# Transformer stack with two attentions, hierarchical attention, feed-forward and routed experts

A Trainium2 kernel in raw Bass, and a series of changes to it. Each change is traced through the code, then its result is given.

The kernel runs four batches through a first attention with a feed-forward branch, a hierarchical attention, a second attention and eight routed experts. TensorE writes all products and transposes into eight PSUM banks. `product_plan` fixes the order in which each bank, or pair of banks, is used, and a `filled` and a `drained` semaphore per place order TensorE against ScalarE and VectorE. Row maxima of the scores are taken partly before the first attention's loop and partly beside it, and all before the second attention's loop, negated into `m_hi` and `m_lo`, and carried by SP's DMAs to the score operands. Pool computes the inverse roots and the coarse sums, and the experts of one batch run beside the next batch.

## The inputs

The reference program's inputs, by name, type and shape:

~~~text
L0_attn_x: float32 [4, 512, 128]
L0_attn_Wq: float32 [128, 128]
L0_attn_Wk: float32 [128, 128]
L0_attn_Wv: float32 [128, 128]
L0_attn_Wo: float32 [128, 128]
L0_attn_bo: float32 [128]
L0_ffn_w_gate: int32 [384, 128]
L0_ffn_w_up: int32 [384, 128]
L0_ffn_w_down: int32 [128, 384]
L1_attn_w_qkv: float32 [3072, 128]
L1_attn_w_out: float32 [128, 1024]
L1_attn_b_out: float32 [128]
L1_ffn_g1: float32 [128]
L1_ffn_g2: float32 [128]
L1_ffn_w_down: float32 [128, 64]
L1_ffn_wq: float32 [64, 64]
L1_ffn_wk: float32 [64, 64]
L1_ffn_wv: float32 [64, 64]
L1_ffn_w_up: float32 [64, 128]
L1_ffn_router_w: float32 [128, 8]
L1_ffn_w1: float32 [8, 128, 256]
L1_ffn_w2: float32 [8, 256, 128]
L1_ffn_w3: float32 [8, 128, 256]
~~~

## The kernel

This version passes the check below. Parts that the changes do not touch are left out, as marked.

~~~python
from contextlib import ExitStack
import concourse.bass as bass
from concourse import mybir
import numpy as np
F32 = mybir.dt.float32
BF16 = mybir.dt.bfloat16
I32 = mybir.dt.int32
U32 = mybir.dt.uint32
ALU = mybir.AluOpType
ACT = mybir.ActivationFunctionType
AX = mybir.AxisListType
P = 128
BATCH, N, D = 4, 512, 128
T = N // P
H = 16
HD0, HD1, HDH = 8, 4, 64
HIDDEN = 384
FC0 = HIDDEN // P
EXPERTS, F = 8, 256
FC1 = F // P
BLOCK = 16
LEVELS = 4
LN_EPS, RMS_EPS, H_EPS = 1e-5, 1e-5, 1e-8
W_SCALE = 1.0 / 127.0
NEG = -1e30
R, C = 2, H // 2
G, GH = 4, 4
SLOT = 64
MROW = 48
Q_PARTS = (0, 1, 2, 0, 1, 0)
K_PARTS = (0, 0, 0, 1, 1, 2)
XT = T + 2
UNITS = G * XT // 2
SOFT = GH * T
P_RING = 6
L0_AT = 5
OT_AT = 6
MT_AT = 3
LAG = 3
MAXIMA = G * SOFT
AHEAD, BESIDE_FROM = (2 * SOFT, MAXIMA), (0, 0)
MAX_FROM = 4
MAX1_FROM = 2
BANK, PLACES = 4, 12
def sharing(place):
    return [BANK + 2 * place, BANK + 2 * place + 1] if place < BANK else [(place - BANK) // 2]
ST_BANKS, O_T_BANKS, O_BANK = (0, 1, 2), ((3, 3), (3, 5)), 6
def smax_bank(a, n):
    early, late = (((0, 1, 2), (4, 5)), ((2, 3), ()))[a]
    banks = early if n < AHEAD[a] else late
    return banks[n % len(banks)]
def mt_bank(a, g):
    return (3 if g < 1 else 7, 3 if g < 2 else 7)[a]
SPREAD_BANK, HOUT_BANK = 7, 4
NORM0_AT = 34
ENDINGS = {1: ("asum",)}
for _t in range(T):
    ENDINGS.update({4 + 6 * _t: ("spread", _t, 0), 6 + 6 * _t: ("spread", _t, 1), 9 + 6 * _t: ("hout", _t)})
def pieces_at(u):
    g = u // 3 + 1
    if g >= G:
        return []
    return projections(g)[4 * (u % 3):4 * (u % 3 + 1)]
def projections(g):
    if g == 0:
        return [("hqk", 0, cc, side, 0) for cc in range(2) for side in range(2)] + \
            [("hv", 0, tp) for tp in range(T // 2)] + \
            [("hqk", 0, cc, side, 1) for cc in range(2) for side in range(2)] + [("hv", 0, XT // 2 - 1)]
    return [("hqk", g, cc, side, ext) for cc in range(2) for side in range(2) for ext in range(2)] + \
        [("hv", g, tp) for tp in range(XT // 2)]
def in_turn(pieces, steps):
    order = []
    for k in range(max(len(pieces), len(steps))):
        order += [("piece", p) for p in pieces[k:k + 1]] + [("step", n) for n in steps[k:k + 1]]
    return order
def maximum_beside(a, n):
    k = n - BESIDE_FROM[a] + AHEAD[a]
    return [k] if AHEAD[a] <= k < MAXIMA else []
def last_turn(a):
    return BESIDE_FROM[a] + MAXIMA - AHEAD[a] + MT_AT - 1
def maxima_at(u):
    if u < MAX1_FROM:
        return [], []
    lo, hi = [(u + k - MAX1_FROM) * AHEAD[1] // (UNITS - MAX1_FROM) for k in range(2)]
    return list(range(lo, (lo + hi) // 2)), list(range((lo + hi) // 2, hi))
def beside_places():
    def hidden(e, fc):
        return [("hidden", e, fc, k) for k in range(2)]
    def output(e, tiles=range(T)):
        return [("output", e, t) for t in tiles]
    def both(e):
        return hidden(e, 0) + output(e - 1, (0, 1)) + hidden(e, 1) + output(e - 1, (2, 3))
# ... lines 93 to 107 left out
BESIDE = beside_places()
EXPERT_ORDER = [item for items in BESIDE.values() for item in items]
def product_plan():
    plans = {}
    state = {}
    def begin(section):
        state.update(plan={}, uses=[0] * PLACES, signals=[0] * PLACES, order=[])
        plans[section] = (state["plan"], state["uses"], state["signals"])
    def use(place, *key, signalled=True):
        order = state["order"]
        since = order[len(order) - order[::-1].index(place):] if place in order else order
        shared = {o: state["uses"][o] for o in sharing(place) if o in since or place not in order}
        state["uses"][place] += 1
        state["signals"][place] += signalled
        order.append(place)
        state["plan"][key] = (place, state["uses"][place], state["signals"][place], shared)
    def expert(kind, e, *piece):
        if kind == "hidden" and piece[1] == 0:
            use(1 + piece[0] if e < MAX_FROM else 2, "ehid", e, piece[0])
        if kind == "output" and piece[0] == 0:
            use(BANK + 6 + e % 2, "ey", e)
    def beside(on, place):
        for item in BESIDE.get(place, []) if on else []:
            expert(*item)
    def maxima(a, n):
        g, i = divmod(n, SOFT)
        use(BANK + smax_bank(a, n), "smax", a, g, i)
        if g and i == MT_AT:
            use(BANK + mt_bank(a, g - 1), "mT", a, g - 1)
    def attention(a):
        for n in range(MAXIMA + LAG):
            g, i = divmod(n, SOFT)
            if g < G:
                use(BANK + ST_BANKS[n % len(ST_BANKS)], "st", a, g, i)
            if i == LAG and g < G:
                use(BANK + O_T_BANKS[a][g % 2], "oT", a, g, signalled=False)
            for k in maximum_beside(a, n):
                maxima(a, k)
            if n == last_turn(a):
                use(BANK + mt_bank(a, G - 1), "mT", a, G - 1)
            if g and i == OT_AT:
                use(BANK + O_BANK, "o", a, g - 1)
            if a == 1 and n in ENDINGS:
                ending(*ENDINGS[n])
        use(BANK + O_BANK, "o", a, G - 1)
    def ending(kind, *piece):
        if kind != "hout":
            use(BANK + SPREAD_BANK, kind, *piece)
        elif piece[0] == 0:
            use(BANK + HOUT_BANK, "hout")
    def junction(b, n):
        if n:
            use(BANK + 2, "xnT")
        if b:
            use(BANK + O_BANK, "aoT", 1)
        if n:
            use(0, "rope", 0)
        if b:
            use(BANK + 4, "up1")
        if n:
            use(BANK + 3, "v0")
# ... lines 169 to 225 left out
PLANS = product_plan()
class Batch:
    def __init__(self, section, reg, ahead):
        self.section, self.reg, self.ahead = section, reg, ahead
    def count(self, per_batch, k):
        k += per_batch * self.ahead
        return k if self.section != "body" else self.reg * per_batch + k
    def plan_count(self, kind, place, k):
        first, body = PLANS["first"][kind][place], PLANS["body"][kind][place]
        if self.section == "first":
            return k
        if self.section == "last":
            return first + (BATCH - 1) * body + k
        return self.reg * body + (first + k)
RINGS = {"hqk", "hv"}
def ring_before(plan):
    reader = {"hqk": "act", "hv": "act"}
    last, found = {}, {}
    for key, (pair, *_) in plan.items():
        before = last.get(pair)
        found[key] = before is not None and reader.get(key[0], 0) == reader.get(before[0], 1)
        last[pair] = key
    return found
LAST_KIND = {section: ring_before(plan[0]) for section, plan in PLANS.items()}
def build(nc, dram, out):
    ctx = ExitStack()
    with ctx:
        def sb(name, shape, dt=F32):
            return ctx.enter_context(nc.sbuf_tensor(name, shape, dt))
        psum = ctx.enter_context(nc.psum_tensor("psum", [P, 8, N], F32))
        primed = []
        def sem(name, per_batch=0, prime=False):
            s = ctx.enter_context(nc.semaphore(name))
            if prime:
                primed.append(s)
            return s, per_batch, int(prime)
# ... lines 262 to 364 left out
        def nth(s, b, k):
            assert k + s[2] > 0
            return s[0], b.count(s[1], k + s[2])
        def fill(b, *key):
            place, _, signal, _ = PLANS[b.section][0][key]
            return filled[place][0], b.plan_count(2, place, signal + 1)
        def drain(b, *key):
            place, use, _, _ = PLANS[b.section][0][key]
            return drained[place][0], b.plan_count(1, place, use + 1)
        def room(b, *key):
            place, use, _, shared = PLANS[b.section][0][key]
            held = 2 if key[0] in RINGS and use > 1 and LAST_KIND[b.section][key] else 1
            return [(place, use - held)] + list(shared.items())
        def ends(b, *key):
            return filled[PLANS[b.section][0][key][0]][0], 1
        def frees(b, *key):
            return drained[PLANS[b.section][0][key][0]][0], 1
        def bank(b, *key):
            place, use, _, _ = PLANS[b.section][0][key]
            if place >= BANK:
                return place - BANK
            return 2 * place + (use % 2 if key[0] in RINGS else 0)
# ... lines 387 to 402 left out
        def beside(moe, place, do):
            for item in BESIDE.get(place, []) if moe else []:
                do(moe, *item)
        def apart(dve, at):
            dve.memset(scratch[:, at:at + 1], 0.0)
        block = ctx.enter_context(nc.Block())
        @block.sync
        def _(sp):
# ... lines 411 to 444 left out
            def load_x(b):
                sp.dma_start(x_sb[:, :, :], x_v[bass.ds(b.count(1, 0), 1), :, :, :].rearrange("a p t d -> (a p) t d"))\
                    .then_inc(x_in[0], 16)
            def stacks(b, a):
                sp.wait_ge(*nth(pv_done, b, a * MAXIMA))
                stack(b, a)
            def rows(b, a):
                for g in range(G):
                    maxima_rows(b, a, g)
            def store(b, last_expert):
                sp.wait_ge(*last_expert)
                sp.dma_start(out_v[bass.ds(b.count(1, 0), 1), :, :, :].rearrange("a p t d -> (a p) t d"),
                             x1[:, :, :]).then_inc(out_done[0], 16)
            def head(b, moe):
                stacks(b, 0)
                rows(b, 0)
                if moe:
                    store(moe, drain(moe, "ey", EXPERTS - 1))
                stacks(b, 1)
            def rest(b, after):
                if after:
                    sp.wait_ge(*nth(base_done, b, 1))
                    load_x(after)
                rows(b, 1)
            load_x(Batch("first", 0, 0))
            sp.wait_ge(setup_dve[0], SETUP_DVE)
            sp.wait_ge(setup_pool[0], SETUP_POOL)
            batches(sp, rest, lambda b, after: None, head, lambda b: store(b, drain(b, "ey", EXPERTS - 1)))
            sp.wait_ge(out_done[0], 16 * BATCH + out_done[2])
        @block.gpsimd
        def _(pool):
# ... lines 476 to 481 left out
            for k, sign in enumerate((-1, 1)):
                pool.affine_select(out=hidden[:, k, :], in_=hidden[:, k, :], compare_op=ALU.is_ge, fill=NEG,
                                   base=0, pattern=[[sign, P]], channel_multiplier=-sign)\
                    .then_inc(setup_pool[0], 1)
            pool.wait_ge(in_first[0], 16 * len(FIRST))
            def inverse_root(b, i, done, k, src, eps):
                pool.tensor_tensor(var_eps[i][:, :], src, w["eps"][:, eps, :], ALU.add).then_inc(done[0], 1)
                pool.wait_ge(*nth(done, b, 2 * k + 1))
                pool.tensor_tensor(rstd[i][:, :], var_eps[i][:, :], w["neg_half"][:, :], ALU.pow)\
                    .then_inc(done[0], 1)
            def norm0(b):
                pool.wait_ge(*nth(stats0_done, b, 2 * T))
                inverse_root(b, 0, rstd0_done, 0, mv[0][:, :, 1], 0)
                pool.wait_ge(*nth(xn_done, b, T))
                pool.tensor_tensor(x_sb[:, :, :], x_sb[:, :, :],
                                   w["bo"][:, :].unsqueeze(1).to_broadcast([P, T, D]), ALU.add)\
                    .then_inc(xb_done[0], 1)
            def head(b, moe):
                pool.wait_ge(*nth(stats1_done, b, 2 * T))
                inverse_root(b, 1, rstd_done, 0, mv[1][:, :, 1], 0)
                pool.wait_ge(*nth(ss_done, b, T))
                inverse_root(b, 1, rstd_done, 1, rms[:, :], 1)
                pool.wait_ge(in_rest[0], 16 * len(REST))
                pool.wait_ge(*drain(b, "xn1T"))
                pool.wait_ge(*nth(hpv_done, b, 0))
                src, at, width = xn1T[:, :], 0, N // 2
                for level in range(1, LEVELS + 1):
                    pair = src.rearrange("p (n two) -> p n two", two=2)
                    if level > 1:
                        pool.wait_ge(*nth(coarse_done, b, level - 1))
                    pool.tensor_tensor(sums[:, at:at + width], pair[:, :, 0], pair[:, :, 1], ALU.add)\
                        .then_inc(coarse_done[0], 1)
                    src, at, width = sums[:, at:at + width], at + width, width // 2
                pool.wait_ge(*nth(coarse_done, b, LEVELS))
                at, to = 0, 0
                for level in range(1, LEVELS + 1):
                    width = N >> level
                    halves = sums[:, at:at + width].rearrange("p (k two i) -> p k two i", two=2, i=BLOCK)
                    half = width // 2
                    for kind, (odd, power) in enumerate(((1, level), (0, level), (0, 0))):
                        scale = w["halves"][:, power:power + 1].unsqueeze(2)\
# ... lines 523 to 540 left out
            def junction(b, after):
# ... lines 542 to 547 left out
                pool.wait_ge(*drain(b, "hout"))
                pool.tensor_tensor(x1[:, :, :], x1[:, :, :], x2[:, :, :], ALU.add).then_inc(acc_done[0], 1)
            batches(pool, rest, junction, head, lambda b: None)
        def take_y(act, b, g):
            act.wait_ge(*nth(hpv_done, b, 3 * (g + 1)))
            for cc in range(2):
                ins = act.activation(wide[:, 2 * g + cc, :], psum[:, bank(b, "hy", g) + cc, :], ACT.Copy)
            ins.then_inc(*frees(b, "hy", g))
        @block.scalar
        def _(act):
# ... lines 558 to 560 left out
            for name in REST:
                act.dma_start(w[name][:], dram[name]).then_inc(in_rest[0], 16)
            act.wait_ge(in_first[0], 16 * len(FIRST))
            act.wait_ge(setup_pool[0], SETUP_POOL)
            def split(b, k, src, side):
                act.wait_ge(*nth(rot_done, b, k + 1))
                if k < 2:
                    act.wait_ge(*nth(stack_in[1], b, 0))
                else:
                    act.wait_ge(*nth(stack_in[0], b, 16 * STACK_DMAS[0]))
                act.activation(parts[:, side, 0, :], src, ACT.Copy).then_inc(hi_done[0], 1)
            def split_rest(b, k, src, side):
                act.wait_ge(*nth(rem_done, b, k + 1))
                act.activation(parts[:, side, 1, :], src, ACT.Copy).then_inc(mid_done[0], 1)
            def attention(b, a):
                for g in range(G):
                    for i in range(SOFT):
                        n = (a * G + g) * SOFT + i
                        width = N - (i % T) * P
                        act.wait_ge(*fill(b, "st", a, g, i))
                        act.wait_ge(*nth(pv_done, b, max(n - P_RING + 1, 0)))
                        act.activation(probs[:, n % P_RING, 0:width], psum[:, bank(b, "st", a, g, i), 0:width],
                                       ACT.Exp, scale=(1.0 / HD0, 1.0 / HD1 ** 0.5)[a])\
                            .then_inc(*frees(b, "st", a, g, i))
                        if i == LAG and g:
                            output(b, a, g - 1)
                output(b, a, G - 1)
            def take_ao(b, a):
                act.wait_ge(*fill(b, "aoT", a))
                act.activation(aoT[:, :], psum[:, bank(b, "aoT", a), :], ACT.Copy).then_inc(*frees(b, "aoT", a))
            def output(b, a, g):
                act.wait_ge(*nth(pv_done, b, (a * G + g + 1) * SOFT))
                if g:
                    act.wait_ge(*fill(b, "o", a, g - 1))
                act.activation(o_sb[:, :], psum[:, bank(b, "oT", a, g), :], ACT.Copy).then_inc(*frees(b, "oT", a, g))
            def expert(b, kind, e, *piece):
                if kind == "output" or piece[1] == 0:
# ... lines 598 to 606 left out
            def junction(b, after):
                if after:
                    act.wait_ge(*fill(after, "xnT"))
                    act.activation(xnT[:, :], psum[:, bank(after, "xnT"), :], ACT.Copy)\
                        .then_inc(*frees(after, "xnT"))
                if b:
                    take_ao(b, 1)
                if after:
                    act.wait_ge(*fill(after, "v0"))
                    act.activation(v_aug[:, :, :, 0:HD0],
                                   psum[:, bank(after, "v0"), :].rearrange("p (t h d) -> p t h d", t=T, h=H),
                                   ACT.Copy).then_inc(*frees(after, "v0"))
                    split(after, 0, rot[:, 0, :], 0)
                if b:
                    act.wait_ge(*fill(b, "tT"))
                    act.activation(hT[:, :], psum[:, bank(b, "tT"), :], ACT.Copy, scale=w["g2"][:, 0:1])\
                        .then_inc(*frees(b, "tT"))
                if after:
                    split_rest(after, 0, rot[:, 0, :], 0)
                    split(after, 1, rot[:, 2, :], 1)
                    split_rest(after, 1, rot[:, 2, :], 1)
                if b:
                    act.wait_ge(*nth(route_done, b, ROUTE_SUB))
                    act.activation(route[:, 1, :, :], route[:, 0, :, :], ACT.Exp).then_inc(route_exp[0], 1)
            def head(b, moe):
                beside(moe, "start", expert)
                beside(moe, "gate", expert)
                for f in range(FC0):
                    act.wait_ge(*fill(b, "ffn", f))
                    if f >= 2:
                        act.wait_ge(*drain(b, "ffn", f - 2))
                    act.activation(silu[f % 2], psum[:, bank(b, "ffn", f), :], ACT.Silu, scale=W_SCALE)\
                        .then_inc(silu_done[0], 1)
                beside(moe, "ffn", expert)
                for n in range(AHEAD[0]):
                    beside(moe, ("max", n), expert)
                attention(b, 0)
                take_ao(b, 0)
                beside(moe, "out0", expert)
                beside(moe, "norm1", expert)
                act.wait_ge(*fill(b, "xn1T"))
                act.activation(xn1T[:, :], psum[:, bank(b, "xn1T"), :], ACT.Copy).then_inc(*frees(b, "xn1T"))
                beside(moe, "xn1T", expert)
                beside(moe, "square", expert)
                act.wait_ge(in_rest[0], 16 * len(REST))
                act.wait_ge(*fill(b, "hT"))
                act.activation(h1T[:, :], psum[:, bank(b, "hT"), :], ACT.Copy, scale=w["g1"][:, 0:1])\
                    .then_inc(*frees(b, "hT"))
                beside(moe, "hT", expert)
                act.wait_ge(*fill(b, "c"))
                act.activation(cT[:, :], psum[0:64, bank(b, "c"), :], ACT.Copy).then_inc(*frees(b, "c"))
                split(b, 2, rot[:, 0, :], 0)
                split_rest(b, 2, rot[:, 0, :], 0)
                act.wait_ge(*fill(b, "v1"))
                act.activation(v_aug[:, :, :, 0:HD1],
                               psum[:, bank(b, "v1"), 0:T * 64].rearrange("p (t h d) -> p t h d", t=T, h=H),
                               ACT.Copy).then_inc(*frees(b, "v1"))
            def rest(b, after):
                def take(key):
# ... lines 666 to 671 left out
                    if key[0] == "hqk":
                        _, _, cc, side, ext = key
                        n0, n = (0, N) if ext == 0 else (N, 2 * P)
                        act.activation((qT, kT)[side][g % 2][:, cc, n0:n0 + n], psum[:, bank(b, *key), 0:n],
                                       ACT.Copy).then_inc(*frees(b, *key))
                        return
                    tp = key[2]
                    if tp == 0 and g >= 2:
                        act.wait_ge(*nth(hpv_done, b, 3 * (g - 1)))
                    act.activation(v_h[:, g % 2, 2 * tp:2 * tp + 2, :],
                                   psum[:, bank(b, *key), :].rearrange("p (t n) -> p t n", t=2),
                                   ACT.Copy).then_inc(*frees(b, *key))
                for key in projections(0):
                    take(key)
# ... lines 686 to 697 left out
            def last(b):
                for item in EXPERT_ORDER:
                    expert(b, *item)
            batches(act, rest, junction, head, last)
        def wide_of(s):
            return s.unsqueeze(2).to_broadcast([P, T, EXPERTS])
        def chain(dve, b, done):
            steps = [done]
            def link(ins, wait=True):
                steps[0] += 1
                ins.then_inc(route_done[0], 1)
                if wait:
                    dve.wait_ge(*nth(route_done, b, steps[0]))
            return link, steps
        def router_start(dve, b):
            link, steps = chain(dve, b, 0)
            dve.wait_ge(*fill(b, "logit"))
            dve.tensor_copy(logit[:, :, :], psum[:, bank(b, "logit"), 0:T * EXPERTS].rearrange(
                "p (t e) -> p t e", t=T)).then_inc(*frees(b, "logit"))
            dve.wait_ge(*drain(b, "logit"))
            apart(dve, 4)
# ... lines 719 to 722 left out
        def router_end(dve, b):
# ... lines 724 to 729 left out
            for k in range(2):
                link(dve.tensor_tensor(route[:, 2 + k, :, :], numbers, wide_of(top_f[:, :, k]), ALU.is_equal))
            link(dve.tensor_tensor(route[:, 2, :, :], route[:, 2, :, :], route[:, 3, :, :], ALU.add))
            dve.wait_ge(*nth(route_exp, b, 1))
            link(dve.tensor_reduce(route_s[:, 0, :], route[:, 1, :, :], AX.X, ALU.add))
            link(dve.reciprocal(route_s[:, 1, :], route_s[:, 0, :]))
            link(dve.tensor_tensor(route[:, 4, :, :], route[:, 1, :, :], wide_of(route_s[:, 1, :]), ALU.mult))
            link(dve.tensor_tensor(route[:, 4, :, :], route[:, 4, :, :], route[:, 2, :, :], ALU.mult))
            link(dve.tensor_reduce(route_s[:, 2, :], route[:, 4, :, :], AX.X, ALU.add))
            link(dve.reciprocal(route_s[:, 3, :], route_s[:, 2, :]))
            link(dve.tensor_tensor(route[:, 5, :, :], route[:, 4, :, :], wide_of(route_s[:, 3, :]), ALU.mult))
            assert steps[0] == ROUTE_STEPS, steps[0]
        def add_expert(dve, b, e):
            dve.wait_ge(*fill(b, "ey", e))
            if e == 0:
                dve.wait_ge(*nth(acc_done, b, 1))
            else:
                dve.wait_ge(*drain(b, "ey", e - 1))
            for t in range(T):
                ins = dve.scalar_tensor_tensor(out=x1[:, t, :], in0=psum[:, bank(b, "ey", e), t * P:(t + 1) * P],
                                               scalar=route[:, 5, t, e:e + 1], in1=x1[:, t, :],
                                               op0=ALU.mult, op1=ALU.add)
            ins.then_inc(*frees(b, "ey", e))
        @block.vector
        def _(dve):
            dve.memset(zeros[:, :], 0.0).then_inc(setup_dve[0], 1)
            dve.memset(ks[:, :, :], 1.0).then_inc(setup_dve[0], 1)
            for k, s in enumerate(primed):
                dve.memset(scratch[:, 8 + k:9 + k], 0.0).then_inc(s, 1)
            dve.wait_ge(in_first[0], 16 * len(FIRST))
            dve.tensor_copy(ident_b[:, :], w["ident"][:, :]).then_inc(setup_dve[0], 1)
            for name in ("gate", "up", "down"):
                dve.tensor_copy(w_f[name][:, :], w_int[name]).then_inc(setup_dve[0], 1)
            dve.wait_ge(setup_pool[0], SETUP_POOL)
            def norm_stats(b, k, src):
                done = (stats0_done, stats1_done)[k]
                for t in range(T):
                    dve.bn_stats(stats[k][:, t, :], src[:, t, :]).then_inc(done[0], 1)
                dve.wait_ge(*nth(done, b, T))
                apart(dve, k)
                for t in range(T):
                    dve.bn_aggr(mv[k][:, t, :], stats[k][:, t, :]).then_inc(done[0], 1)
            def norm(b, k, src, dst, done):
                for t in range(T):
                    dve.tensor_scalar(dst[:, t, :], src[:, t, :], mv[k][:, t, 0:1], rstd[k][:, t:t + 1],
                                      ALU.subtract, ALU.mult).then_inc(done[0], 1)
            def norm0(b):
                dve.wait_ge(*nth(rstd0_done, b, 2))
                norm(b, 0, x_sb, xn, xn_done)
            def stats0(b):
                dve.wait_ge(*nth(x_in, b, 16))
                norm_stats(b, 0, x_sb)
            def square_sums(b, k, src):
                apart(dve, 2 + k)
                for t in range(T):
                    dve.tensor_tensor_reduce(ao[:, t, :], src[:, t, :], src[:, t, :], 1.0 / D, 0.0,
                                             ALU.mult, ALU.add, rms[:, t:t + 1]).then_inc(ss_done[0], 1)
            def rms_norm(b, k, src):
                dve.wait_ge(*nth(rstd_done, b, 2 * k))
                for t in range(T):
                    dve.tensor_scalar(ao[:, t, :], src[:, t, :], rstd[1][:, t:t + 1], None, ALU.mult)\
                        .then_inc(h_done[0], 1)
            def rotate(b, k, i, table, side):
# ... lines 793 to 796 left out
                dve.tensor_tensor(rot[:, i + 1, :], psum[:, bank(b, *key) + 1, :], w[table][:, 1, :], ALU.mult)\
                    .then_inc(*frees(b, *key))
                dve.wait_ge(*drain(b, *key))
                dve.tensor_tensor(rot[:, i, :], rot[:, i, :], rot[:, i + 1, :], ALU.add).then_inc(rot_done[0], 1)
            def split(b, k, i, side):
                dve.wait_ge(*nth(hi_done, b, k + 1))
# ... lines 803 to 807 left out
            def row_maxima(b, a, g, i):
                t = i % T
                width = (t + 1) * P
                s = psum[:, bank(b, "smax", a, g, i), 0:width]
                dve.wait_ge(*fill(b, "smax", a, g, i))
                dve.tensor_reduce(maxima[:, g % 2, i:i + 1], s, AX.X, ALU.max)\
                    .then_inc(*frees(b, "smax", a, g, i))
            def negate_maxima(b, a, g):
                src = psum[0:SOFT, bank(b, "mT", a, g), 0:P]
                dve.wait_ge(*fill(b, "mT", a, g))
                if g >= 2:
                    dve.wait_ge(*nth(m_in[g - 2], b, M_DMAS * 16 * (a + 1)))
                dve.tensor_scalar(m_hi[:, g % 2, :], src, -1.0, None, ALU.mult).then_inc(m_hi_done[0], 1)
                dve.wait_ge(*nth(m_hi_done, b, a * G + g + 1))
                dve.scalar_tensor_tensor(out=m_lo[:, g % 2, :], in0=src, scalar=-1.0, in1=m_hi[:, g % 2, :],
                                         op0=ALU.mult, op1=ALU.subtract).then_inc(*frees(b, "mT", a, g))
            def normalise(b, a, g):
                hd = (HD0, HD1)[a]
                o = psum[:, bank(b, "o", a, g), :].rearrange("p (t j d) -> p t j d", t=T, j=GH)
                dve.wait_ge(*fill(b, "o", a, g))
                dve.reciprocal(o_rc[:, g % 2, :, :], o[:, :, :, HD0]).then_inc(orc_done[0], 1)
                dve.wait_ge(*nth(orc_done, b, a * G + g + 1))
                dve.tensor_tensor(
                    ao[:, :, 0:H * hd].rearrange("p t (h d) -> p t h d", d=hd)[:, :, g * GH:(g + 1) * GH, :],
                    o[:, :, :, 0:hd], o_rc[:, g % 2, :, :].unsqueeze(3).to_broadcast([P, T, GH, hd]), ALU.mult)\
                    .then_inc(*frees(b, "o", a, g))
            def maxima_step(b, a, n):
                g, i = divmod(n, SOFT)
                row_maxima(b, a, g, i)
                if g and i == MT_AT:
                    negate_maxima(b, a, g - 1)
            def attention(b, a, after):
                for n in range(MAXIMA):
                    g, i = divmod(n, SOFT)
                    for k in maximum_beside(a, n):
                        maxima_step(b, a, k)
                    if n == last_turn(a):
                        negate_maxima(b, a, G - 1)
                    if g and i == OT_AT:
                        normalise(b, a, g - 1)
                    if after and n == NORM0_AT:
                        stats0(after)
                    if after and n == NORM0_AT + 8:
                        norm0(after)
                    if a == 1 and n in ENDINGS:
                        ending(b, *ENDINGS[n])
                normalise(b, a, G - 1)
            def widen(b, t):
                dve.tensor_copy(rc_wide[:, t % 2, :, :],
                                a_rc[:, 1, t, :].unsqueeze(2).to_broadcast([P, H, HDH]))\
                    .then_inc(wide_rc[0], 1)
            def ending(b, kind, *piece):
                if kind == "asum":
                    dve.wait_ge(*fill(b, "asum"))
                    dve.scalar_tensor_tensor(
                        out=a_rc[:, 0, :, :], in0=psum[:, bank(b, "asum"), 0:T * H].rearrange(
                            "p (t h) -> p t h", t=T), scalar=H_EPS, in1=a_sum[:, 0:T, :],
                        op0=ALU.add, op1=ALU.add).then_inc(*frees(b, "asum"))
                    dve.wait_ge(*drain(b, "asum"))
                    dve.reciprocal(a_rc[:, 1, :, :], a_rc[:, 0, :, :]).then_inc(arc_done[0], 1)
                    dve.wait_ge(*nth(arc_done, b, 1))
                    widen(b, 0)
                    widen(b, 1)
                elif kind == "spread":
                    t, half = piece
                    y = wide[:, 4 * half:4 * half + 4, t * P:(t + 1) * P]
                    if t == 0 and half == 0:
                        dve.wait_ge(*drain(b, "hy", G - 1))
                    dve.wait_ge(*fill(b, "spread", t, half))
                    dve.tensor_tensor(y, psum[:, bank(b, "spread", t, half), :].rearrange("p (c n) -> p c n", c=4),
                                      y, ALU.mult).then_inc(*frees(b, "spread", t, half))
                    if half == 1 and t + 2 < T:
                        widen(b, t + 2)
                elif piece[0] == T - 1:
                    dve.wait_ge(*nth(base_done, b, 1))
                    dve.wait_ge(*fill(b, "hout"))
                    dve.tensor_tensor(x1[:, :, :], psum[:, bank(b, "hout"), :].rearrange("p (t d) -> p t d", t=T),
                                      x1[:, :, :], ALU.add).then_inc(*frees(b, "hout"))
            def expert(b, kind, e, *piece):
                if kind == "output":
# ... lines 888 to 894 left out
                dve.tensor_tensor(wide[:, 2 * (e % 2) + fc, :], psum[:, bank(b, "ehid", e, fc) + 1, :],
                                  esilu[fc], ALU.mult).then_inc(*frees(b, "ehid", e, fc))
            def junction(b, after):
                if not b:
                    stats0(after)
                    norm0(after)
                if b:
                    dve.wait_ge(*fill(b, "up1"))
                    dve.tensor_tensor(x2[:, :, :], psum[:, bank(b, "up1"), :].rearrange("p (t d) -> p t d", t=T),
                                      xn1[:, :, :], ALU.add).then_inc(*frees(b, "up1"))
                    dve.wait_ge(*drain(b, "up1"))
                    square_sums(b, 1, x2)
# ... lines 907 to 916 left out
            def head(b, moe):
# ... lines 918 to 921 left out
                for f in range(FC0):
                    dve.wait_ge(*nth(silu_done, b, f + 1))
                    dve.scalar_tensor_tensor(out=wide[:, L0_AT + f, :], in0=psum[:, bank(b, "ffn", f) + 1, :],
                                             scalar=W_SCALE * W_SCALE, in1=silu[f % 2],
                                             op0=ALU.mult, op1=ALU.mult).then_inc(*frees(b, "ffn", f))
                beside(moe, "ffn", expert)
                for n in range(AHEAD[0]):
# ... lines 929 to 933 left out
                dve.tensor_tensor(x_sb[:, :, :], psum[:, bank(b, "out0"), :].rearrange("p (t d) -> p t d", t=T),
                                  x_sb[:, :, :], ALU.add).then_inc(*frees(b, "out0"))
                dve.wait_ge(*drain(b, "out0"))
                norm_stats(b, 1, x_sb)
# ... lines 938 to 949 left out
            def rest(b, after):
                def extract(u):
# ... lines 952 to 956 left out
                    for q in range(4):
                        rows = slice(32 * q, 32 * q + 32)
                        ins = dve.tensor_tensor(
                            s32[rows, u % 2, :, :], pair[rows, :, rows],
                            w["band"][rows, kind, :].unsqueeze(1).to_broadcast([32, 2 * GH, 32]), ALU.add)
                    ins.then_inc(*frees(b, "hs", u))
                    dve.wait_ge(*drain(b, "hs", u))
                    dve.tensor_reduce(hmx[:, u % 2, :], s32[:, u % 2, :, :], AX.X, ALU.max)\
# ... lines 965 to 989 left out
            def last(b):
                for n, item in enumerate(EXPERT_ORDER):
                    if n == len(BESIDE["start"]):
                        router_end(dve, b)
                    expert(b, *item)
            batches(dve, rest, junction, head, last)
        @block.tensor
        def _(pe):
# ... lines 998 to 1022 left out
            def turn_maxima(b, a, g):
                k = product(b, "mT", a, g)
                pe.wait_ge(*drain(b, "smax", a, g, SOFT - 1))
                pe.transpose(psum[0:SOFT, k, 0:P], maxima[:, g % 2, :], ident).then_inc(*ends(b, "mT", a, g))
            def scores_k(b, a, g, i):
                j, kb = i // T, i % T
# ... lines 1029 to 1044 left out
            def turn_output(b, a, g):
                k = product(b, "o", a, g)
                pe.wait_ge(*drain(b, "oT", a, g))
                for t in range(T):
                    ins = pe.transpose(psum[:, k, t * P:(t + 1) * P], o_sb[:, t * P:(t + 1) * P], ident)
                ins.then_inc(*ends(b, "o", a, g))
            def ending(b, kind, *piece):
                if kind == "asum":
                    k = product(b, "asum")
                    pe.wait_ge(*nth(hsum_done, b, UNITS))
                    for t in range(T):
                        to = psum[:, k, t * H:(t + 1) * H]
                        for i in range(2):
                            ins = pe.matmul(to, w["scatter"][:, i, t * P:(t + 1) * P], a_sum[:, T + i, :],
                                            start=(t == 0 and i == 0), stop=(i == 1), skip_group_check=True)
                    ins.then_inc(*ends(b, "asum"))
                elif kind == "spread":
                    t, half = piece
                    k = product(b, "spread", t, half)
                    pe.wait_ge(*nth(wide_rc, b, t + 1))
                    for c in range(4):
                        h = 2 * (4 * half + c)
                        ins = pe.transpose(psum[:, k, c * P:(c + 1) * P],
                                           rc_wide[:, t % 2, h:h + 2, :].rearrange("p h d -> p (h d)"), ident)
                    ins.then_inc(*ends(b, "spread", t, half))
                else:
                    t = piece[0]
                    k = bank(b, "hout")
                    if t == 0:
                        product(b, "hout")
                    pe.wait_ge(*drain(b, "spread", t, 1))
                    for c in range(8):
                        ins = pe.matmul(psum[:, k, t * P:(t + 1) * P], wide[:, c, t * P:(t + 1) * P],
                                        w["out"][:, c, :], start=(t == 0 and c == 0), stop=(c == 7),
                                        skip_group_check=True)
                    if t == T - 1:
                        ins.then_inc(*ends(b, "hout"))
            def maxima_step(b, a, n):
                g, i = divmod(n, SOFT)
                if n == 0:
                    pe.wait_ge(*nth(stack_in[a], b, 16 * STACK_DMAS[a]))
                scores_q(b, a, g, i)
                if g and i == MT_AT:
                    turn_maxima(b, a, g - 1)
            def attention(b, a):
                for n in range(MAXIMA + LAG):
                    g, i = divmod(n, SOFT)
                    if g < G:
                        scores_k(b, a, g, i)
                    if i == LAG and g < G:
                        product(b, "oT", a, g)
                    if n >= LAG:
                        weigh(b, a, *divmod(n - LAG, SOFT))
                    for k in maximum_beside(a, n):
                        maxima_step(b, a, k)
                    if n == last_turn(a):
                        turn_maxima(b, a, G - 1)
                    if g and i == OT_AT:
                        turn_output(b, a, g - 1)
                    if a == 1 and n in ENDINGS:
                        ending(b, *ENDINGS[n])
                turn_output(b, a, G - 1)
            def turn_ao(b, a):
                k = product(b, "aoT", a)
                pe.wait_ge(*drain(b, "o", a, G - 1))
                for t in range(T):
                    ins = pe.transpose(psum[:, k, t * P:(t + 1) * P], ao[:, t, :], ident)
                ins.then_inc(*ends(b, "aoT", a))
            def expert(b, kind, e, *piece):
# ... lines 1114 to 1134 left out
                if t == T - 1:
                    ins.then_inc(*ends(b, "ey", e))
            pe.wait_ge(in_first[0], 16 * len(FIRST))
            pe.wait_ge(setup_pool[0], SETUP_POOL)
            pe.wait_ge(setup_dve[0], SETUP_DVE)
            def rope(b, k):
                bk = product(b, "rope", k)
                for swap in range(2):
                    ins = pe.matmul(psum[:, bk + swap, :], w["qk0"][:, 2 * k + swap, :], xnT[:, :],
                                    start=True, stop=True)
                ins.then_inc(*ends(b, "rope", k))
# ... lines 1146 to 1175 left out
            def head(b, moe):
# ... lines 1177 to 1202 left out
                beside(moe, "norm1", expert)
                pe.wait_ge(in_rest[0], 16 * len(REST))
                turn4(b, ("xn1T",), xn1, xn1_done, 0)
                beside(moe, "xn1T", expert)
# ... lines 1207 to 1306 left out
            def last(b):
                for item in EXPERT_ORDER:
                    expert(b, *item)
# ... lines 1310 to 1313 left out
M_DMAS = 2 * R
STACK_DMAS = (2 * 6 * R + R, 2 * 6 * R + R + 2 * R)
COARSE_STEPS = LEVELS * 4
ROUTE_SUB = T + 1
ROUTE_STEPS = 2 * T + 12
SETUP_DVE = 2 + 4
SETUP_POOL = 7
RESIDENT = {
# ... lines 1322 to 1328 left out
FIRST = ["qk0", "ident", "v0", "gate", "up", "rope0", "o0", "down", "bo", "neg_half", "eps"]
REST = [k for k in RESIDENT if k not in FIRST]
def head_order(hd):
    r, d, c = np.meshgrid(np.arange(R), np.arange(hd), np.arange(C), indexing="ij")
    return ((R * c + r) * hd + d).reshape(-1)
def rope_table(hd):
    inv = (1.0 / 10000.0 ** (np.arange(0, hd, 2, dtype=np.float32) / np.float32(hd))).astype(np.float32)
    ang = (np.arange(N, dtype=np.float32)[:, None] * inv[None, :]).astype(np.float32)
    d = head_order(hd) % hd
    sign = np.where(d % 2 == 0, -1.0, 1.0)[:, None]
    return np.stack([np.cos(ang).T[d // 2], np.sin(ang).T[d // 2] * sign], 1).astype(np.float32)
def constants():
# ... lines 1341 to 1345 left out
    c["halves"] = np.tile((0.5 ** np.arange(LEVELS + 1)).astype(np.float32), (P, 1))
# ... lines 1347 to 1359 left out
    c["numbers"] = np.tile(np.arange(EXPERTS, dtype=np.float32), (P, 1))
    return c
def swapped(order):
    return order ^ 1
def kernel(**inputs):
# ... lines 1365 to 1368 left out
    def chunks(m):
        return m.reshape(-1, P, m.shape[1]).transpose(1, 0, 2)
# ... lines 1371 to 1391 left out
    for name, v in arrays.items():
        v = np.ascontiguousarray(v)
        sent[f"in_{name}"] = v
        dram[name] = nc.dram_tensor(f"in_{name}", v.shape, mybir.dt.from_np(v.dtype), kind="ExternalInput").ap()
    out = nc.dram_tensor("out", (BATCH, N, D), F32, kind="ExternalOutput").ap()
# ... lines 1397 to 1399 left out
~~~

## The check

Each version is built for the chip and then run in the instruction-level simulator with its race detector on. The run must end, and the outputs must be finite and agree with the reference within bounds. A version can fail by a data race (a PSUM bank conflict among them), a semaphore race, a deadlock, NaN or inf, wrong values, a read of memory that it has not written, or a refusal by the build. The simulator fills memory that was never written with NaN and refuses most reads of bytes that still belong to an earlier tile.

## Change 1, to the kernel above

~~~diff
--- before.py
+++ after.py
@@ -501,7 +501,6 @@
                 inverse_root(b, 1, rstd_done, 0, mv[1][:, :, 1], 0)
                 pool.wait_ge(*nth(ss_done, b, T))
                 inverse_root(b, 1, rstd_done, 1, rms[:, :], 1)
-                pool.wait_ge(in_rest[0], 16 * len(REST))
                 pool.wait_ge(*drain(b, "xn1T"))
                 pool.wait_ge(*nth(hpv_done, b, 0))
                 src, at, width = xn1T[:, :], 0, N // 2
@@ -638,7 +637,7 @@
                     act.activation(silu[f % 2], psum[:, bank(b, "ffn", f), :], ACT.Silu, scale=W_SCALE)\
                         .then_inc(silu_done[0], 1)
                 beside(moe, "ffn", expert)
-                for n in range(AHEAD[0]):
+                for n in range(G * SOFT):
                     beside(moe, ("max", n), expert)
                 attention(b, 0)
                 take_ao(b, 0)
@@ -753,9 +752,12 @@
         @block.vector
         def _(dve):
             dve.memset(zeros[:, :], 0.0).then_inc(setup_dve[0], 1)
-            dve.memset(ks[:, :, :], 1.0).then_inc(setup_dve[0], 1)
+            dve.memset(ks[:, :, :], 0.0).then_inc(setup_dve[0], 1)
             for k, s in enumerate(primed):
                 dve.memset(scratch[:, 8 + k:9 + k], 0.0).then_inc(s, 1)
+            dve.wait_ge(setup_dve[0], 2)
+            for r in range(R):
+                dve.memset(ks[SLOT * r + 32:SLOT * (r + 1), :, :], 1.0).then_inc(setup_dve[0], 1)
             dve.wait_ge(in_first[0], 16 * len(FIRST))
             dve.tensor_copy(ident_b[:, :], w["ident"][:, :]).then_inc(setup_dve[0], 1)
             for name in ("gate", "up", "down"):
~~~

The change drops the Pool wait on `in_rest` in `head`, lengthens ScalarE's `("max", n)` loop, and fills `ks` by a zero memset plus `R` memsets of ones. Two things are to be checked: whether `drain(b, "xn1T")` orders the `REST` loads before Pool reads `w["halves"]`, and whether every wait for `SETUP_DVE` on `setup_dve` still protects what its engine reads next.

TensorE's `head` has `pe.wait_ge(in_rest[0], 16 * len(REST))` in front of `turn4(b, ("xn1T",), xn1, xn1_done, 0)`. ScalarE's copy into `xn1T` waits for `fill(b, "xn1T")`, and its `frees(b, "xn1T")` is what Pool's `drain(b, "xn1T")` counts. `halves` is not in `FIRST`, so it is among those loads, and of the entries of `w`, `inverse_root` reads only `eps` and `neg_half`, which are in `FIRST`. The loads are ordered before Pool through TensorE and ScalarE.

`setup_dve` now gets eight increments: `zeros`, three on `ks`, `ident_b`, `gate`, `up`, `down`. The sixth is `gate`, so `SETUP_DVE` covers `ks` for SP, and `ident_b` and `gate` for TensorE.

The `up` and `down` copies stand before `stats0` in VectorE's queue, which is strict FIFO by the Trainium skill's page "PSUM — Partial Sum Buffer". TensorE's `rope` multiplies `xnT`, made from the `xn` that `norm` writes after eight `stats0_done` increments and Pool's `rstd0_done`. The feed-forward products come later, in `head`, so both copies precede their readers. The zeros left in `ks` lie in rows 0 to 31 of each slot, below `MROW` = 48 and inside the 48 rows that six parts of `HD0` rows fill. ScalarE's added steps find no pieces: the kernel above passes with ScalarE's and VectorE's loops both stopping at `AHEAD[0]`, so `BESIDE` holds no `("max", n)` place past it and `BESIDE.get(place, [])` is empty.

Verdict: it passes the check.

Result: the version passed the check.

## Change 2, to the kernel above

~~~diff
--- before.py
+++ after.py
@@ -38,19 +38,19 @@
 MT_AT = 3
 LAG = 3
 MAXIMA = G * SOFT
-AHEAD, BESIDE_FROM = (2 * SOFT, MAXIMA), (0, 0)
+AHEAD, BESIDE_FROM = (2 * SOFT, 3 * SOFT), (0, 24)
 MAX_FROM = 4
-MAX1_FROM = 2
+MAX1_FROM = 3
 BANK, PLACES = 4, 12
 def sharing(place):
     return [BANK + 2 * place, BANK + 2 * place + 1] if place < BANK else [(place - BANK) // 2]
-ST_BANKS, O_T_BANKS, O_BANK = (0, 1, 2), ((3, 3), (3, 5)), 6
+ST_BANKS, O_T_BANK, O_BANK = (0, 1, 2), 3, 6
 def smax_bank(a, n):
-    early, late = (((0, 1, 2), (4, 5)), ((2, 3), ()))[a]
+    early, late = (((0, 1, 2), (4, 5)), ((2, 3), (5, 7)))[a]
     banks = early if n < AHEAD[a] else late
     return banks[n % len(banks)]
 def mt_bank(a, g):
-    return (3 if g < 1 else 7, 3 if g < 2 else 7)[a]
+    return (3 if g < 1 else 7, 3 if g < 2 else 4)[a]
 SPREAD_BANK, HOUT_BANK = 7, 4
 NORM0_AT = 34
 ENDINGS = {1: ("asum",)}
@@ -140,7 +140,7 @@
             if g < G:
                 use(BANK + ST_BANKS[n % len(ST_BANKS)], "st", a, g, i)
             if i == LAG and g < G:
-                use(BANK + O_T_BANKS[a][g % 2], "oT", a, g, signalled=False)
+                use(BANK + O_T_BANK, "oT", a, g, signalled=False)
             for k in maximum_beside(a, n):
                 maxima(a, k)
             if n == last_turn(a):
~~~

The change leaves the last quarter of the second attention's row maxima to run beside that attention, puts every `oT` in bank 3, and moves the second attention's later `mT` products to bank 4. Two things are to be checked: whether each `oT` group is copied out before the next enters `O_T_BANK`, and whether `mT` can get bank 4 given when `hout` holds and releases `HOUT_BANK`.

Every `oT` now sits in bank 3. At step i = `LAG` of group g, TensorE issues the score product first and then `product(b, "oT", a, g)`. Its last `weigh` of group g-1 was one step earlier, so ScalarE's `output(b, a, g - 1)` finds `pv_done` complete and `o` of group g-2 already turned. It frees bank 3, and this place holds.

`hout` takes bank 4 at step 9. Its quarters are issued at 9, 15, 21 and 27, and `ends(b, "hout")` is attached only to the one at 27. For a = 1, `maximum_beside` gives k = n + 24, so k = 51, where i = `MT_AT`, also falls at step 27. It brings `mT` of group 2, which `mt_bank` now puts in bank 4.

Both engines run `maximum_beside` before `ENDINGS` within a step. TensorE's `turn_maxima` needs `hout` drained, but the last quarter of `hout` comes after it. VectorE's `negate_maxima` waits for `fill(b, "mT", a, g)`, and its `frees(b, "hout")` comes after that. Each waits for the other, and neither can move.

Verdict: it deadlocks.

Result: the version deadlocked.

~~~text
DeadlockException: Deadlock detected!
simulate(): machine quiescent with 6 timeline(s) still parked — deadlock:
  Core 0: DVE waits for PE, PE waits for DVE.
  The program has branches, so an instruction said to be still to come may never run.
  Core 0: DVE is stuck at I-9430 (FusedRegOps, just before kernel.py:820): filled_8 (Sem108) is 17 and must be >= 19. PE I-6563 (Matmult, kernel.py:1026) would add 1, but comes 1 instruction after I-6562, where PE is stuck; 25 more instructions would add to it.
  Core 0: PE is stuck at I-6562 (EventSemaphore, just before kernel.py:1026): drained_8 (Sem120) is 17 and must be >= 18. DVE I-3487 (TensorScalarPtr, kernel.py:822) would add 1, but comes 3 instructions after I-9430, where DVE is stuck; 25 more instructions would add to it.
[cut]
~~~

## Change 3, to the kernel above

~~~diff
--- before.py
+++ after.py
@@ -836,13 +836,11 @@
                 row_maxima(b, a, g, i)
                 if g and i == MT_AT:
                     negate_maxima(b, a, g - 1)
+                if n == MAXIMA - 1:
+                    negate_maxima(b, a, G - 1)
             def attention(b, a, after):
                 for n in range(MAXIMA):
                     g, i = divmod(n, SOFT)
-                    for k in maximum_beside(a, n):
-                        maxima_step(b, a, k)
-                    if n == last_turn(a):
-                        negate_maxima(b, a, G - 1)
                     if g and i == OT_AT:
                         normalise(b, a, g - 1)
                     if after and n == NORM0_AT:
@@ -859,10 +857,8 @@
             def ending(b, kind, *piece):
                 if kind == "asum":
                     dve.wait_ge(*fill(b, "asum"))
-                    dve.scalar_tensor_tensor(
-                        out=a_rc[:, 0, :, :], in0=psum[:, bank(b, "asum"), 0:T * H].rearrange(
-                            "p (t h) -> p t h", t=T), scalar=H_EPS, in1=a_sum[:, 0:T, :],
-                        op0=ALU.add, op1=ALU.add).then_inc(*frees(b, "asum"))
+                    dve.tensor_scalar(a_rc[:, 0, :, :], psum[:, bank(b, "asum"), 0:T * H].rearrange(
+                        "p (t h) -> p t h", t=T), H_EPS, None, ALU.add).then_inc(*frees(b, "asum"))
                     dve.wait_ge(*drain(b, "asum"))
                     dve.reciprocal(a_rc[:, 1, :, :], a_rc[:, 0, :, :]).then_inc(arc_done[0], 1)
                     dve.wait_ge(*nth(arc_done, b, 1))
~~~

The change removes the maxima work from VectorE's `attention`, negates the last group inside `maxima_step`, and computes `a_rc` from the `asum` product and `H_EPS` alone. Two things are to be checked: whether every `smax` and `mT` product TensorE issues has a VectorE reader that frees its bank, and whether `a_rc` holds the full sum without `a_sum[:, 0:T, :]` added.

`AHEAD[0]` is 32, so VectorE's `head` loop covers maxima 0 to 31 of the first attention. TensorE's `attention` still runs `maxima_step` for `maximum_beside(0, n)`, which is k = n + 32. Number 32 goes to bank 4 at step 0, 33 to bank 5 at step 1, and 34 to bank 4 at step 2. The `room` of number 34 asks that number 32 be drained, and only `row_maxima` gives that `frees(b, "smax", a, g, i)`. No VectorE line issues it for k of 32 or more of the first attention any longer.

TensorE therefore stops at step 2. VectorE's `attention` goes straight to `normalise(b, a, 0)` at step 22 and waits for `fill(b, "o", a, g)`. TensorE gives that fill in `turn_output` at its own step 22, behind the stop. Neither engine advances.

The second place is a fault too. TensorE's `asum` sums only `a_sum[:, T + i, :]`, tiles 4 and 5, so tiles 0 to 3 would be missing from `a_rc`. It belongs to step 1 of the second attention, which is never reached.

Verdict: it deadlocks.

Result: the version deadlocked.

~~~text
DeadlockException: Deadlock detected!
simulate(): machine quiescent with 25 timeline(s) still parked — deadlock:
  core 0 I-2816: parked on SemWait { wait: SyncWait { sync_type: semaphore, id: 110, ant_name: Some("filled_10"), wait_mode: sem_ge_imm, wait_value: Some(2), wait_reg: None }, receive_overhead_ns: 7 }
  core 0 I-2818: parked on DeviceAcquire { device: Engine { engine: DVE, component: WAIT_STAGE }, role: OTHER, parts: DeviceParts { mask: 65535, mode: 0 } }
  core 0 I-2820: parked on DeviceAcquire { device: Engine { engine: DVE, component: WAIT_STAGE }, role: OTHER, parts: DeviceParts { mask: 65535, mode: 0 } }
  core 0 I-2822: parked on DeviceAcquire { device: Engine { engine: DVE, component: WAIT_STAGE }, role: OTHER, parts: DeviceParts { mask: 65535, mode: 0 } }
[cut]
~~~
